# A change to a kernel

A Trainium2 kernel in raw Bass. Each change is traced through the code before it is run; then its result is given, and at the end why.

## The inputs

From the reference program:

~~~python
kernel_name = 'mk_lm_tower_d1_tok_ids1024_r4_02018a'
~~~

The reference program's inputs, by name, type and shape:

~~~text
x: int32 [2, 1024]
L0_tok_W: float32 [50257, 256]
L0_attn_Wqkv_w: float32 [768, 256]
L0_attn_Wqkv_b: float32 [768]
L0_attn_out_w: float32 [256, 256]
L0_attn_out_b: float32 [256]
L0_ffn_w1: float32 [8, 256, 1024]
L0_ffn_w2: float32 [8, 1024, 256]
~~~

## The kernel

This version passes the check below. Parts that the changes do not touch are left out, as marked.

~~~python
from contextlib import ExitStack
import concourse.bass as bass
from concourse import mybir
ACT = mybir.ActivationFunctionType
ALU = mybir.AluOpType
AX = mybir.AxisListType
F32 = mybir.dt.float32
BF16 = mybir.dt.bfloat16
I32 = mybir.dt.int32
P = 128
B = 2
S = 1024
D = 256
HD = 16
NEXP = 8
ROUNDS = 3
HG = 4
GROUPS = D // (HD * HG)
GW = HD * HG
BG = B * GROUPS
STEPS = ROUNDS * BG
TB = S // P
NT = B * TB
KS = 96
KM = 99
EPS = 1e-5
KEY_SCALE = HD ** -0.5
NEG = -10000.0
ROW_LOW = -3.0e38
NAT = []
for _i in range(TB):
    for _c in range(1 if _i < 4 else 2):
        _w = P * (_i + 1) if _i < 4 else (512 if _c == 0 else P * (_i - 3))
        _nh = 4 if _w == 128 else 2 if _w == 256 else 1
        for _h in range(0, HG, _nh):
            NAT.append((_i, _c, list(range(_h, _h + _nh)), 512 * _c, _w, _i < 4 or _c == 1))
NN = len(NAT)
QUADS = []
for _t in range(2):
    for _j in range(4 * (_t + 1)):
        _k = max(0, _j - 4 * _t)
        QUADS.append((_t, _j, 512 - P * _k, P * _k, _j >= 4 * _t))
NQ = len(QUADS)
def head_chunks(w):
    if w > 256:
        return [[0], [1], [2], [3]], 512
    return [[0, 1], [2, 3]], w
CHUNKS_TO = [0]
MASKS_TO = [0]
for _q in QUADS:
    CHUNKS_TO.append(CHUNKS_TO[-1] + len(head_chunks(_q[2])[0]))
    MASKS_TO.append(MASKS_TO[-1] + _q[4])
NC, NM = CHUNKS_TO[-1], MASKS_TO[-1]
RING3 = 3
ORDER = """
    A A
    B B A A B B V
    B A A B max1 V A B B A copy1
    B ctx0 A B A V ctx1
    B A A B V hi A
    B B V B A A rest B V copy0 A A
# ... lines 62 to 69 left out
def plan_step():
    plan, a, v = [], 0, -2
    chunks = iter([("st", qd, c) for qd in range(NQ) for c in range(len(head_chunks(QUADS[qd][2])[0]))])
    for word in ORDER.split():
        if word == "A":
            plan.append(("nat", a))
            a += 1
        elif word == "B":
            plan.append(next(chunks))
        elif word == "V":
            plan.append(("pv", v))
            v += 1
        elif word[-1].isdigit():
            plan.append((word[:-1], int(word[-1])))
        else:
            plan.append((word,))
    return plan
PLAN = plan_step()
NAT_HALF = sum(c[0] < 4 for c in NAT)
def plan_experts():
    order = [("turn", 2), ("turn", 3), ("mul", 2), ("turn", 4), ("mul", 3)]
    for e in range(5, NEXP):
        order += [("turn", e), ("mul", e - 1)]
    order.append(("mul", NEXP - 1))
    plan, c = [], 0
    for kind, e in order:
        for part in range(4):
            plan.append((kind, e, part))
            if order.index((kind, e)) >= 6:
                more = min(NN - c, 1 if kind == "turn" else 2)
                plan += [("nat", k) for k in range(c, c + more)]
                c += more
    plan += [("nat", k) for k in range(c, NN)]
    plan.insert(plan.index(("mul", NEXP - 1, 2)), ("max",))
    return plan
EXPERT_PLAN = plan_experts()
TAIL = [(kind, a) for kind in ("ctx", "out") for a in range(4)]
TAIL_AT = dict(zip((0, 2, 5, 8, 14, 19, 24, 29), range(len(TAIL))))
TAIL_FIRST = len(TAIL)
TAIL += [("norm", 0), ("norm", 1), ("ctx", 4), ("ctx", 5), ("norm", 2), ("norm", 3), ("ffn", 0), ("out", 4), ("out", 5),
         ("ctx", 6), ("ctx", 7), ("ffn", 1), ("out", 6), ("out", 7), ("ffn", 2), ("ffn", 3),
         ("norm", 4), ("norm", 5), ("ffn", 4), ("ffn", 5), ("norm", 6), ("norm", 7), ("ffn", 6), ("ffn", 7)]
TAIL_BANK = [3 + u % 3 if u < TAIL_FIRST else (3, 4, 5, 0, 1, 2)[(u - TAIL_FIRST) % 6] for u in range(len(TAIL))]
TAIL_BY_ACT = [u >= TAIL_FIRST and kind in ("ctx", "norm") for u, (kind, _) in enumerate(TAIL)]
PIECES_Q = (0, 1, 2, 0, 1, 0)
PIECES_K = (0, 0, 0, 1, 1, 2)
LOADS = len(PIECES_Q) + len(PIECES_K) + 1
CWRITES = 3
PROJ_WRITES = 48
WBASE = PROJ_WRITES // 3 * 16
def wait_alone(eng, sem, value, tally):
    eng.wait_ge(sem, value)
    eng.sem_inc(tally, 1)
class Step:
    def __init__(self, i, off):
        self.i, self.off = i, off
        self.n = 3 * i + off
        self.u = off % 3
        self.q = i + off // 3
    def bank(self, per_step, k):
        return (per_step * self.off + k) % RING3
    def add(self, d):
        return Step(self.i, self.off + d)
def over_steps(eng, step):
    step(Step(0, 0), has_ctx=False, has_split=False, has_next=True)
    turns = (STEPS - BG) // 3
    with eng.Fori(0, turns) as i:
        for k in range(3):
            step(Step(i, 1 + k), has_ctx=True, has_split=True, has_next=True)
    step(Step(turns, 1), has_ctx=True, has_split=True, has_next=True)
    with eng.Fori(turns, turns + 2) as i:
        for k in range(3):
            step(Step(i, 2 + k), has_ctx=True, has_split=False, has_next=True)
    step(Step(turns + 2, 2), has_ctx=True, has_split=False, has_next=False)
def layer(nc, x, tok_w, wqkv, bqkv, out_w, out_b, w1, w2, out):
    with ExitStack() as ctx:
        def sb(name, shape, dt):
            return ctx.enter_context(nc.sbuf_tensor(name, shape, dt))
        def sem(name):
            return ctx.enter_context(nc.semaphore(name))
        q_d = nc.dram_tensor("q_parts", [BG, 3, 2, GW, 512], BF16, kind="Internal").ap()
        k_d = nc.dram_tensor("k_parts", [BG, 3, GW, S], BF16, kind="Internal").ap()
        v_d = nc.dram_tensor("v_ones", [BG, P, TB, 2 * GW], F32, kind="Internal").ap()
        c_d = nc.dram_tensor("context", [BG, P, TB * GW], F32, kind="Internal").ap()
        ps = ctx.enter_context(nc.psum_tensor("ps", [P, 8, 512], F32))
        ST_BANK, NAT_BANK, PV_BANK, MISC_BANK = 0, 3, 6, 7
        W_BANK = (MISC_BANK, PV_BANK)
# ... lines 157 to 169 left out
        idx_f = sb("idx_f", [NT, P], F32)
        idx = sb("idx", [P, NT], I32)
        bias_row = sb("bias_row", [4, P], F32)
        bias_p = sb("bias_p", [4, P], F32)
        identf = sb("identf", [P, P], F32)
        identb = sb("identb", [P, P], BF16)
        mask_l = sb("mask_l", [P, P], BF16)
        mask_r = sb("mask_r", [P, P], BF16)
        stats = sb("stats", [P, NT, 6], F32)
        mv = sb("mv", [P, NT, 2], F32)
        var = sb("var", [P, NT], F32)
        std = sb("std", [P, NT], F32)
        rstd = sb("rstd", [P, NT], F32)
        hn = sb("hn", [P, 4, D], F32)
        vt = sb("vt", [P, 4, GROUPS, HG, 2, HD], F32)
        w12 = sb("w12", [P, 2, D], F32)
        work = sb("work", [P, 12288], F32)
        qst = sb("qst", [P, 3, HG * S], BF16)
        kst = sb("kst", [P, 3, HG * S], BF16)
        vst = sb("vst", [P, 3, TB, HG, 2 * HD], F32)
        mx = sb("mx", [P, HG, TB, 2], F32)
        negm = sb("negm", [P, 2, HG * 4], F32)
        mrest = sb("mrest", [P, 2, HG * 4], F32)
        msp = sb("msp", [P, 2, 3, HG * 4], BF16)
        mrow = sb("mrow", [48, 2, P], BF16)
        cT = sb("cT", [P, 2, 512], F32)
        rden = sb("rden", [P, 16], F32)
# ... lines 197 to 203 left out
        w1T = work[:, 8192:12288].rearrange("p (u k n) -> p u k n", u=2, k=8)
# ... lines 205 to 212 left out
        consts, ones_set = sem("consts"), sem("ones_set")
# ... lines 214 to 229 left out
        w_turned, w_evac = sem("w_turned"), sem("w_evac")
        w_mul, w_acc = sem("w_mul"), sem("w_acc")
        stack_in = [sem(f"stack_in{u}") for u in range(3)]
        max_in = [sem(f"max_in{T}") for T in range(2)]
        scratch = [sem(f"scratch{u}") for u in range(3)]
        nat_ready, nat_used = sem("nat_ready"), sem("nat_used")
        max_neg, max_split = sem("max_neg"), sem("max_split")
        max_turned, max_rows = sem("max_turned"), sem("max_rows")
        st_ready, exp_done, mask_done, prob_used = (sem("st_ready"), sem("exp_done"),
                                                    sem("mask_done"), sem("prob_used"))
        pv_copied = sem("pv_copied")
        ctx_turned, den_ready, ctx_ready = sem("ctx_turned"), sem("den_ready"), sem("ctx_ready")
        split_act, split_pool = sem("split_act"), sem("split_pool")
# ... lines 243 to 248 left out
        pool_tally, pe_tally = sem("pool_tally"), sem("pe_tally")
# ... lines 250 to 257 left out
        RING = 6
        def norm_ahead(kind, a, c):
            if kind == "turn" and a == 0:
                return 0
            return c + 1 if kind == "qk" and a == 0 and c < 3 else None
        by_dve = [j[0] == "v" for j in jobs]
        def copied(e, k):
            if by_dve[k]:
                e.wait_ge(job_dve, sum(by_dve[:k + 1]))
            else:
                e.wait_ge(job_act, k + 1 - sum(by_dve[:k + 1]))
        def tail_read(e, u):
            if TAIL_BY_ACT[u]:
                e.wait_ge(tail_act, sum(TAIL_BY_ACT[:u + 1]))
            else:
                e.wait_ge(tail_dve, u + 1 - sum(TAIL_BY_ACT[:u + 1]))
        block = ctx.enter_context(nc.Block())
        @block.sync
        def _(sp):
            sp.dma_start(idx_row[:], x.rearrange("b (k p) -> (b k) p", p=P)).then_inc(in_x, 16)
            sp.dma_start(bias_row[:], bqkv[0:2 * D].rearrange("(m p) -> m p", p=P)).then_inc(in_x, 16)
            for m in range(4):
                for g in range(2):
                    row = m * P + g * GW
                    sp.dma_start(wn[g * GW:(g + 1) * GW, m, :],
                                 wqkv[row:row + GW, :].rearrange("(h d) c -> d h c", h=HG)).then_inc(in_w, 16)
            sp.dma_start(wn[:, 4:6, :], wqkv[2 * D:3 * D, :].rearrange("(m p) c -> p m c", p=P)).then_inc(in_w, 16)
            sp.dma_start(own[:], out_w.rearrange("(m p) c -> p m c", p=P)).then_inc(in_w, 16)
# ... lines 286 to 317 left out
            def context_out(s):
                sp.wait_ge(ctx_ready, 2 * s.n + 2)
                sp.dma_start(c_d[s.n % BG], cn[:].rearrange("p j d h -> p (j d h)")).then_inc(scratch[s.u], 16)
                sp.sem_inc(scratch[s.u], 16 * (CWRITES - 1))
# ... lines 322 to 328 left out
            def step(s, has_ctx, has_split, has_next, has_load=True):
                max_to_stack(s, 1)
                if not has_load and has_next:
                    load_contexts(range(GROUPS), 7, 7, 6)
                if has_load:
                    if has_ctx:
                        sp.wait_ge(prob_used, NQ * s.n)
                        sp.wait_ge(scratch[s.u], WBASE + 16 * CWRITES * (s.q - 1))
                    load(s.add(2))
                if has_ctx:
                    c = s.add(-1)
                    at = c.n % BG
                    if not has_split:
                        sp.wait_ge(scratch[c.u], WBASE + 16 * CWRITES * c.q)
                        context_out(c)
                if has_split:
                    sp.wait_ge(q_rows, 2 * c.n + 1)
                    for a in range(2):
                        sp.dma_start(q_d[at, a].rearrange("T r t -> r T t"),
                                     qT1[a * GW:(a + 1) * GW, :].rearrange("r (T t) -> r T t", T=2)).then_inc(scratch[c.u], 16)
                    sp.wait_ge(q_rows, 2 * c.n + 2)
                    sp.dma_start(q_d[at, 2].rearrange("T r t -> r T t"),
                                 qT2[:].rearrange("r (T t) -> r T t", T=2)).then_inc(scratch[c.u], 16)
                if has_next:
                    max_to_stack(s.add(1), 0)
# ... lines 354 to 367 left out
            for T in range(2):
                sp.wait_ge(ctx_ready, 2 * STEPS - 1 + T)
                sp.dma_start(cx[:, NT - TB + 4 * T:NT - TB + 4 * T + 4, D - GW:D],
                             cn[:, 4 * T:4 * T + 4].rearrange("p j d h -> p j (d h)")).then_inc(ctx_last[T], 16)
# ... lines 372 to 377 left out
        def _(pool):
            count = [0]
            def link(ins):
                count[0] += 1
                ins.then_inc(pchain, 1)
                pool.wait_ge(pchain, count[0])
            link(pool.memset(identf[:], 0.0))
            pool.affine_select(out=identf[:], in_=identf[:], compare_op=ALU.not_equal, fill=1.0,
                               base=0, pattern=[[-1, P]], channel_multiplier=1).then_inc(consts, 1)
            pool.wait_ge(consts, 1)
            pool.tensor_copy(identb[:], identf[:]).then_inc(consts, 1)
            link(pool.memset(mask_l[:], 0.0))
            pool.affine_select(out=mask_l[:], in_=mask_l[:], compare_op=ALU.not_equal, fill=125.0,
                               base=0, pattern=[[-1, P]], channel_multiplier=1).then_inc(consts, 1)
            link(pool.memset(mask_r[:], 0.0))
            pool.affine_select(out=mask_r[:], in_=mask_r[:], compare_op=ALU.is_ge, fill=NEG / 125.0,
                               base=0, pattern=[[-1, P]], channel_multiplier=1).then_inc(consts, 1)
            pool.memset(vt[:], 1.0).then_inc(consts, 1)
            pool.wait_ge(idx_ready, 1)
            for k in range(NT):
                pool.indirect_dma_start(
                    out=h[:, k, :], out_offset=None, in_=tok_w,
                    in_offset=bass.IndirectOffsetOnAxis(ap=idx[:, k:k + 1], axis=0)).then_inc(gathered[k // 4], 16)
            def load_w1(e):
                if e >= 4:
                    pool.wait_ge(w_turned, 4 * (e - 1))
                pool.dma_start(w1b[:, e % 2], w1[e].rearrange("(k p) n -> p k n", p=P)).then_inc(w1_loaded[e % 2], 16)
            def load_w2(e):
                if e >= 4:
                    pool.wait_ge(w_mul, e - 1)
                pool.dma_start(w2b[:, e % 2], w2[e].rearrange("(k p) n -> p k n", p=P)).then_inc(w2_loaded[e % 2], 16)
            pool.wait_ge(w_mul, 2)
            for e in range(2, 4):
                load_w1(e)
                load_w2(e)
            pool.wait_ge(consts, 5)
            for u in range(2):
                pool.memset(kst[KS:KM, u, :], 1.0).then_inc(ones_set, 1)
                pool.wait_ge(ones_set, u + 1)
            pool.wait_ge(hn_ready, 4)
            pool.wait_ge(in_b, 16 * 2)
            pool.tensor_tensor(h[:], h[:], bias_o[:].unsqueeze(1).broadcast_to([P, NT, D]),
                               ALU.add).then_inc(h_biased, 1)
            pool.wait_ge(h_biased, 1)
            for r in range(4):
                pool.wait_ge(part_out[r], 16 * 8)
            pool.memset(kst[KS:KM, 2, :], 1.0).then_inc(ones_set, 1)
            pool.wait_ge(ones_set, 3)
            load_w1(4)
            for e in range(5, NEXP):
                load_w1(e)
                load_w2(e - 1)
            load_w2(NEXP - 1)
            def split_max(s, T):
                done = 8 * s.n + 4 * T
                wait_alone(pool, max_neg, 2 * s.n + T + 1, pool_tally)
                if not (isinstance(s.n, int) and s.n == 0):
                    wait_alone(pool, max_turned, 2 * s.n + T - 1, pool_tally)
                pool.tensor_copy(msp[:, T, 0, :], negm[:, T]).then_inc(max_split, 1)
                wait_alone(pool, max_split, done + 1, pool_tally)
                pool.tensor_tensor(mrest[:, T], negm[:, T], msp[:, T, 0, :], ALU.subtract).then_inc(max_split, 1)
                wait_alone(pool, max_split, done + 2, pool_tally)
                pool.tensor_copy(msp[:, T, 1, :], mrest[:, T]).then_inc(max_split, 1)
                wait_alone(pool, max_split, done + 3, pool_tally)
                pool.tensor_tensor(msp[:, T, 2, :], mrest[:, T], msp[:, T, 1, :], ALU.subtract).then_inc(max_split, 1)
            def step(s, has_ctx, has_split, has_next):
                c = s.add(-1)
                for what, *at in PLAN:
                    if what == "parts" and has_next:
                        split_max(s.add(1), at[0])
                    if what == "st" and QUADS[at[0]][4] and at[1] == len(head_chunks(QUADS[at[0]][2])[0]) - 1:
                        qd = at[0]
                        pitch = head_chunks(QUADS[qd][2])[1]
                        wait_alone(pool, exp_done, NC * s.n + CHUNKS_TO[qd + 1], pool_tally)
                        v = prob[:, qd % 3, 0:HG * pitch].rearrange("p (h c) -> p h c", c=pitch)[:, :, 0:P]
                        pool.affine_select(out=v, in_=v, compare_op=ALU.is_ge, fill=0.0, base=0,
                                           pattern=[[0, HG], [1, P]], channel_multiplier=-1).then_inc(mask_done, 1)
                    if what == "rest" and has_split:
                        wait_alone(pool, split_act, 2 * c.n + 1, pool_tally)
                        pool.tensor_tensor(crest[:], cn[:].rearrange("p j d h -> p j (d h)"), qn[:, :, 0, :],
                                           ALU.subtract).then_inc(split_pool, 1)
                    if what == "low" and has_split:
                        wait_alone(pool, split_act, 2 * c.n + 2, pool_tally)
                        pool.tensor_tensor(qn[:, :, 2, :], crest[:], qn[:, :, 1, :], ALU.subtract).then_inc(split_pool, 1)
            split_max(Step(0, 0), 0)
            split_max(Step(0, 0), 1)
            over_steps(pool, step)
        @block.scalar
        def _(act):
            for e in range(2):
                act.dma_start(w1b[:, e], w1[e].rearrange("(k p) n -> p k n", p=P)).then_inc(w_first[e], 16)
                act.wait_ge(in_w, 16 * 10)
                act.dma_start(w2b[:, e], w2[e].rearrange("(k p) n -> p k n", p=P)).then_inc(w_second[e], 16)
            def w_copies(e, r):
                for k in range(4):
                    act.wait_ge(w_turned, 4 * e + k + 1)
                    act.copy(w1T[:, r, 2 * k:2 * k + 2, :].rearrange("p a n -> p (a n)"),
                             ps[:, (4 * e + k) % 3, :]).then_inc(w_evac, 1)
            def make_mid(x_n):
                act.wait_ge(x_rest, x_n + 1)
                act.copy(parts[x_n % 4][:, 1, :], rs[:, x_n % 3, :]).then_inc(x_mid, 1)
            act.wait_ge(bias_ready, 1)
            x_n = 0
            for k, (kind, a, c) in enumerate(jobs):
# ... lines 482 to 490 left out
                if not by_dve[k]:
# ... lines 492 to 498 left out
                    elif kind == "wqkv":
                        w = 512 if c == 0 else 256
                        act.copy(wT[:, a, 512 * c:512 * c + w], bank[:, 0:w]).then_inc(job_act, 1)
                    elif kind == "wo":
                        act.copy(woT[:].rearrange("p k n -> p (k n)"), bank).then_inc(job_act, 1)
                    else:
                        act.copy(xT[:, :, 256 * a:256 * a + 256],
                                 bank.rearrange("p (k n) -> p k n", k=2)).then_inc(job_act, 1)
                if kind == "qk":
                    copied(act, k)
                    if x_n >= 4:
                        act.wait_ge(part_out[x_n % 4], 32 * (x_n // 4))
                    act.copy(parts[x_n % 4][:, 0, :], xs[:, x_n % 3, :]).then_inc(x_hi, 1)
                    if a >= 1:
                        make_mid(x_n - 1)
                    x_n += 1
                if kind == "v" and a % 2 == 0:
                    make_mid(x_n - 1)
            for e in range(2, NEXP):
                w_copies(e, e % 2)
            def tail_roots(n, count):
                act.wait_ge(e_var, n + count)
                act.activation(std[:, 4 * n:4 * (n + count)], var[:, 4 * n:4 * (n + count)],
                               ACT.Sqrt).then_inc(e_std, count)
            def copy_context(s, T):
                act.wait_ge(prob_used, NQ * s.n + (4 if T == 0 else NQ))
                act.copy(cT[:, T, :], ps[:, PV_BANK, :]).then_inc(pv_copied, 1)
            def copy_max(s, T):
                act.wait_ge(max_turned, 2 * s.n + T + 1)
                if not (isinstance(s.n, int) and s.n == 0):
                    act.wait_ge(max_in[T], 48 * s.n)
                act.copy(mrow[:, T, :], misc_bf[0:48, 0:P]).then_inc(max_rows, 1)
            def exps(s, qd, ci):
                w = QUADS[qd][2]
                chunks, pitch = head_chunks(w)
                if ci == 0 and not (isinstance(s.n, int) and NQ * s.n + qd < 3):
                    act.wait_ge(prob_used, NQ * s.n + qd - 2)
                ch, n = CHUNKS_TO[qd] + ci, len(chunks[ci])
                act.wait_ge(st_ready, NC * s.n + ch + 1)
                src = ps[:, ST_BANK + s.bank(NC, ch), 0:n * w].rearrange("p (h c) -> p h c", c=w)
                first = chunks[ci][0] * pitch
                dst = prob[:, qd % 3, first:first + n * pitch].rearrange("p (h c) -> p h c", c=pitch)[:, :, 0:w]
                act.activation(dst, src, ACT.Exp).then_inc(exp_done, 1)
            def step(s, has_ctx, has_split, has_next):
                c = s.add(-1)
                for what, *at in PLAN:
                    if what == "st":
                        exps(s, *at)
                    if what == "copy" and (at[0] == 0 or has_ctx):
                        copy_context(s if at[0] == 0 else c, at[0])
                    if what == "hi" and has_split:
                        act.wait_ge(ctx_ready, 2 * c.n + 2)
                        act.copy(qn[:, :, 0, :], cn[:].rearrange("p j d h -> p j (d h)")).then_inc(split_act, 1)
                    if what == "mid" and has_split:
                        act.wait_ge(split_pool, 2 * c.n + 1)
                        act.copy(qn[:, :, 1, :], crest[:]).then_inc(split_act, 1)
                    if what == "qt" and has_split:
                        act.wait_ge(q_turned, 2 * s.n - 1 + at[0])
                        if at[0] == 0:
                            act.copy(qT1[:], misc_bf).then_inc(q_rows, 1)
                        else:
                            act.copy(qT2[:], misc_bf[0:GW, :]).then_inc(q_rows, 1)
                    if what == "max" and at[0] == 0 and has_next:
                        copy_max(s.add(1), 0)
                    if what == "max" and at[0] == 1:
                        copy_max(s, 1)
            copy_max(Step(0, 0), 0)
            over_steps(act, step)
            tail_roots(0, 2)
            copy_context(Step(0, STEPS - 1), 1)
            for u in range(TAIL_FIRST, len(TAIL)):
                kind, a = TAIL[u]
                if (kind, a) in (("ctx", 6), ("norm", 6)):
                    tail_roots(2 if kind == "ctx" else 3, 1)
                if TAIL_BY_ACT[u]:
                    act.wait_ge(tail_done, u + 1)
                    act.copy(xT[:, :, 256 * a:256 * a + 256],
                             ps[:, TAIL_BANK[u], :].rearrange("p (k n) -> p k n", k=2)).then_inc(tail_act, 1)
        @block.vector
        def _(dve):
            count = [0]
            def link(ins):
                count[0] += 1
                ins.then_inc(dchain, 1)
                dve.wait_ge(dchain, count[0])
# ... lines 584 to 600 left out
            dve.tensor_copy(bias_p[:].rearrange("m (g d h) -> m g d h", d=HD, h=HG),
                            bias_row[:].rearrange("m (g h d) -> m g d h", h=HG, d=HD)).then_inc(rows_ready, 1)
            dve.wait_ge(rows_turned, 1)
            dve.tensor_copy(idx[:], misc[:, 0:NT]).then_inc(idx_ready, 1)
# ... lines 605 to 620 left out
            def make_low(x_n):
                dve.wait_ge(x_mid, x_n + 1)
                dve.tensor_tensor(parts[x_n % 4][:, 2, :], rs[:, x_n % 3, :], parts[x_n % 4][:, 1, :],
                                  ALU.subtract).then_inc(x_lo, 1)
            def w_add(e, r, first=False):
                dve.wait_ge(w_mul, e + 1)
                if not first:
                    dve.wait_ge(w_acc, e)
                dve.tensor_tensor(w12[:], w12[:], ps[:, W_BANK[r], :].rearrange("p (m n) -> p m n", m=2), ALU.add).then_inc(w_acc, 1)
            x_n = 0
            for k, (kind, a, c) in enumerate(jobs):
                n = norm_ahead(kind, a, c)
                if n is not None:
                    dve.wait_ge(gathered[n], 64)
                    norm_stats(n, var_ready)
                    if n >= 1:
                        dve.wait_ge(job_done, jobs.index(("turn", 2 * n - 1, 0)) + 1)
                    normalise(n, std_ready, hn).then_inc(hn_ready, 1)
                if kind == "turn" and a == 0:
# ... lines 640 to 646 left out
                if kind == "v":
                    if a % 2 == 0:
                        make_low(x_n - 1)
                    dve.wait_ge(job_done, k + 1)
                    for r in range(2):
                        blk = 2 * a + r
                        if blk < 4:
                            dve.wait_ge(consts, 5)
                        else:
                            dve.wait_ge(vt_out[blk % 4], 16 * (blk // 4))
                        last = dve.tensor_tensor(
                            vt[:, blk % 4, :, :, 0, :],
                            ps[:, k % RING, 256 * r:256 * r + 256].rearrange("p (g h d) -> p g h d", g=GROUPS, h=HG),
                            bias_v[:].rearrange("p (g h d) -> p g h d", g=GROUPS, h=HG), ALU.add)
                    last.then_inc(job_dve, 1)
            def row_max(s, c):
                i, half, heads, k0, w, diag = NAT[c]
                dve.wait_ge(nat_ready, NN * s.n + c + 1)
                if c == 0 and not (isinstance(s.n, int) and s.n == 0):
                    dve.wait_ge(max_neg, 2 * s.n)
                src = ps[:, NAT_BANK + s.bank(NN, c), 0:w * len(heads)].rearrange("p (h c) -> p h c", c=w)
                dve.tensor_reduce(mx[:, heads[0]:heads[-1] + 1, i, half], src, AX.X, ALU.max).then_inc(nat_used, 1)
            def finish_max(s, T):
                dve.wait_ge(nat_used, NN * s.n + (NN if T else NAT_HALF))
                if not (isinstance(s.n, int) and s.n == 0):
                    dve.wait_ge(max_split, 8 * s.n + 4 * T - 4)
                dve.tensor_reduce(negm[:, T].rearrange("p (h i) -> p h i", h=HG), mx[:, :, 4 * T:4 * T + 4, :],
                                  AX.X, ALU.max, negate=True).then_inc(max_neg, 1)
            def divide(s, T):
                dve.wait_ge(ctx_turned, 2 * s.n + T + 1)
                tile = misc.rearrange("p (j h c) -> p j h c", j=4, h=HG)
                dve.reciprocal(rden[:].rearrange("p (j h) -> p j h", j=4), tile[:, :, :, HD]).then_inc(den_ready, 1)
                dve.wait_ge(den_ready, 2 * s.n + T + 1)
                if T == 0 and not (isinstance(s.n, int) and s.n == 0):
                    p = s.add(-1)
                    dve.wait_ge(scratch[p.u], WBASE + 16 * CWRITES * (p.q + 1))
                dve.tensor_tensor(
                    cn[:, 4 * T:4 * T + 4].rearrange("p j d h -> p j h d"), tile[:, :, :, 0:HD],
                    rden[:].rearrange("p (j h) -> p j h", j=4).unsqueeze(3).broadcast_to([P, 4, HG, HD]),
                    ALU.mult).then_inc(ctx_ready, 1)
            def tail_unit(u):
                kind, a = TAIL[u]
                if TAIL_BY_ACT[u]:
                    return
                bank = ps[:, TAIL_BANK[u], :].rearrange("p (k n) -> p k n", k=2)
                dve.wait_ge(tail_done, u + 1)
                if kind in ("ctx", "norm"):
                    dve.tensor_copy(xT[:, :, 256 * a:256 * a + 256], bank).then_inc(tail_dve, 1)
                    return
                dve.tensor_tensor(h[:, 2 * a:2 * a + 2, :], h[:, 2 * a:2 * a + 2, :], bank, ALU.add).then_inc(tail_dve, 1)
                if kind == "out":
                    tail_read(dve, u)
                    for k in range(2 * a, 2 * a + 2):
                        last = dve.bn_stats(stats[:, k, :], h[:, k, :])
                    link(last)
                    for k in range(2 * a, 2 * a + 2):
                        last = dve.bn_aggr(mv[:, k, :], stats[:, k, :])
                    link(last)
                    if a % 2 == 1:
                        n = a // 2
                        dve.tensor_scalar_add(var[:, 4 * n:4 * n + 4], mv[:, 4 * n:4 * n + 4, 1], EPS).then_inc(e_var, 1)
            def tail_norm(n):
                normalise(n, e_std, hn2).then_inc(e_hn, 1)
            def step(s, has_ctx, has_split, has_next):
                for what, *at in PLAN:
                    if what == "nat" and not has_next:
                        if at[0] == 0:
                            dve.wait_ge(h_biased, 1)
                        if at[0] in TAIL_AT:
                            tail_unit(TAIL_AT[at[0]])
                    if what == "nat" and has_next:
                        row_max(s.add(1), at[0])
                        if at[0] in (NAT_HALF - 1, NN - 1):
                            finish_max(s.add(1), at[0] // (NN - 1))
                    if what == "ctx" and has_ctx:
                        divide(s.add(-1), at[0])
            for what, at, *part in [u for u in EXPERT_PLAN if u[0] != "max"]:
                if what == "nat":
                    row_max(Step(0, 0), at)
                    if at in (NAT_HALF - 1, NN - 1):
                        finish_max(Step(0, 0), at // (NN - 1))
                if what == "mul" and part[0] == 3:
                    w_add(at, at % 2)
            over_steps(dve, step)
            divide(Step(0, STEPS - 1), 0)
            tail_norm(0)
            divide(Step(0, STEPS - 1), 1)
# ... lines 734 to 739 left out
        def _(pe):
            pe.wait_ge(consts, 1)
            pe.wait_ge(rows_ready, 2)
            pe.transpose(misc[:, 0:NT], idx_f[:], identf[0:NT, 0:NT])
            pe.transpose(misc[:, NT:NT + 4], bias_p[:], identf[0:4, 0:4]).then_inc(rows_turned, 1)
            def turn_w(e, part):
                r = e % 2
                if part == 0:
                    if e < 2:
                        pe.wait_ge(w_first[r], 16)
                    else:
                        pe.wait_ge(w1_loaded[r], 16 * (e // 2))
                if 4 * e + part >= 3:
                    pe.wait_ge(w_evac, 4 * e + part - 2)
                for k in range(2 * part, 2 * part + 2):
                    for kc in range(2):
                        at = 256 * (k % 2) + P * kc
                        last = pe.transpose(ps[:, (4 * e + part) % 3, at:at + P],
                                            w1b[:, r, kc, P * k:P * (k + 1)], identf[:])
                last.then_inc(w_turned, 1)
            def mul_w(e, part):
                r, m, half = e % 2, part // 2, part % 2
                if part == 0:
                    pe.wait_ge(w_evac, 4 * e + 4)
                    if e < 2:
                        pe.wait_ge(w_second[r], 16)
# ... lines 766 to 773 left out
            for k, (kind, a, c) in enumerate(jobs):
                if kind == "turn" and a == 0:
# ... lines 776 to 781 left out
                    for e in range(2):
                        for part in range(4):
                            mul_w(e, part)
                    pe.wait_ge(w_evac, 8)
                if k >= RING:
                    copied(pe, k - RING)
# ... lines 788 to 815 left out
                last.then_inc(job_done, 1)
            for k in range(len(jobs) - RING, len(jobs)):
                copied(pe, k)
            def row_scores(s, c):
                i, half, heads, k0, w, diag = NAT[c]
                if not (isinstance(s.n, int) and NN * s.n + c < 3):
                    pe.wait_ge(nat_used, NN * s.n + c - 2)
                for x_h, a in enumerate(heads):
                    q0 = 2048 * (i // 4) + 512 * a + P * (i % 4)
                    o = ps[:, NAT_BANK + s.bank(NN, c), x_h * w:(x_h + 1) * w]
                    last = pe.matmul(o, qst[0:KS, s.u, q0:q0 + P],
                                     kst[0:KS, s.u, S * a + k0:S * a + k0 + w], start=True, stop=not diag)
                    if diag:
                        last = pe.matmul(o[:, w - P:w], mask_l[:], mask_r[:], start=False, stop=True)
                last.then_inc(nat_ready, 1)
            def key_scores(s, qd, ci):
                T, j, w, off, diag = QUADS[qd]
                chunks, pitch = head_chunks(w)
                ch = CHUNKS_TO[qd] + ci
                if j == 0 and ci == 0:
                    pe.wait_ge(max_in[T], 48 * (s.n + 1))
                if not (isinstance(s.n, int) and NC * s.n + ch < 3):
                    pe.wait_ge(exp_done, NC * s.n + ch - 2)
                for x_h, a in enumerate(chunks[ci]):
                    t0 = 2048 * T + 512 * a + off
                    last = pe.matmul(ps[:, ST_BANK + s.bank(NC, ch), x_h * w:(x_h + 1) * w],
                                     kst[0:KM, s.u, S * a + P * j:S * a + P * (j + 1)],
                                     qst[0:KM, s.u, t0:t0 + w], start=True, stop=True)
                last.then_inc(st_ready, 1)
# ... lines 845 to 856 left out
            def turn_max(s, T):
                wait_alone(pe, max_split, 8 * s.n + 4 * T + 4, pe_tally)
                pe.transpose(misc_bf[0:48, 0:P], msp[:, T].rearrange("p a r -> p (a r)"), identb[:]).then_inc(max_turned, 1)
# ... lines 860 to 881 left out
            def tail_unit(u):
                kind, a = TAIL[u]
                bank = ps[:, TAIL_BANK[u], :]
                before = [v for v in range(u) if TAIL_BANK[v] == TAIL_BANK[u]]
                if before:
                    tail_read(pe, before[-1])
                elif u < TAIL_FIRST:
                    pe.wait_ge(nat_used, NN * STEPS)
                if kind in ("ctx", "norm"):
                    if kind == "norm":
                        pe.wait_ge(e_hn, a // 2 + 1)
                    elif a < 4:
                        pe.wait_ge(ctx_in[0], 16 * GROUPS)
                    else:
                        pe.wait_ge(ctx_in[1], 16 * (GROUPS - 1))
                        pe.wait_ge(ctx_last[(a - 4) // 2], 16)
                    src = cx if kind == "ctx" else hn2
                    for kc in range(2):
                        for r in range(2):
                            last = pe.transpose(bank[:, 256 * kc + P * r:256 * kc + P * (r + 1)],
                                                src[:, 2 * a + r, kc * P:(kc + 1) * P], identf[:])
                else:
                    tail_read(pe, TAIL.index(("ctx" if kind == "out" else "norm", a)))
                    w = woT if kind == "out" else w12
                    for r in range(2):
                        k = 2 * a + r
                        for kc in range(2):
                            last = pe.matmul(bank[:, D * r:D * (r + 1)], xT[:, kc, k * P:(k + 1) * P], w[:, kc, :],
                                             start=(kc == 0), stop=(kc == 1))
                last.then_inc(tail_done, 1)
            def step(s, has_ctx, has_split, has_next):
                nxt, c = s.add(1), s.add(-1)
                for what, *at in PLAN:
                    if what == "nat" and not has_next and at[0] in TAIL_AT:
                        tail_unit(TAIL_AT[at[0]])
                    if what == "nat" and has_next:
                        if at[0] == 0:
                            pe.wait_ge(stack_in[nxt.u], 16 * LOADS * (nxt.q + 1))
                        row_scores(nxt, at[0])
                    if what == "st":
                        key_scores(s, *at)
                    if what == "pv" and (at[0] >= 0 or has_ctx):
                        values(*((s, at[0]) if at[0] >= 0 else (c, NQ + at[0])))
                    if what == "ctx" and has_ctx:
                        turn_context(c, at[0])
                    if what == "qt" and has_split:
                        turn_queries(c, at[0])
                    if what == "max" and at[0] == 0 and has_next:
                        if has_split:
                            pe.wait_ge(q_rows, 2 * s.n)
                        elif has_ctx:
                            pe.wait_ge(ctx_ready, 2 * s.n)
                        else:
                            pe.wait_ge(max_rows, 2)
                        turn_max(nxt, 0)
                    if what == "max" and at[0] == 1:
                        pe.wait_ge(max_rows, 2 * s.n + 1)
                        turn_max(s, 1)
            pe.wait_ge(consts, 5)
            for what, *at in EXPERT_PLAN:
                if what == "turn":
                    turn_w(*at)
                if what == "mul":
                    mul_w(*at)
                if what == "nat":
# ... lines 947 to 949 left out
                if what == "max":
                    pe.wait_ge(w_acc, NEXP - 1)
                    turn_max(Step(0, 0), 0)
            pe.wait_ge(ones_set, 3)
            pe.wait_ge(w_evac, 4 * NEXP)
            pe.wait_ge(w_acc, NEXP)
            over_steps(pe, step)
            last_step = Step(0, STEPS - 1)
# ... lines 958 to 963 left out
def kernel(**inputs):
# ... lines 965 to 971 left out
    for name in names:
        a = np.ascontiguousarray(inputs[name])
        arrays[f"in_{name}"] = a
        args.append(nc.dram_tensor(f"in_{name}", a.shape, mybir.dt.from_np(a.dtype), kind="ExternalInput").ap())
    args.append(nc.dram_tensor("out", (B, S, D), F32, kind="ExternalOutput").ap())
# ... lines 977 to 979 left out
~~~

## The check

Each version is built for the chip and then run in the instruction-level simulator with its race detector on. The run must end, and the outputs must be finite and agree with the reference within bounds. A version can fail by a data race, a semaphore race, a deadlock, NaN or inf, wrong values, a read of memory that it has not written, or a refusal by the build. The simulator fills memory that was never written with NaN and refuses most reads of bytes that still belong to an earlier tile. The race detector takes semaphore waits and drains, with what follows from them, as order. Queue order serves between TensorE's matmuls and transposes, except in the row-tile case below; on another engine it does not order a compute instruction's write after an earlier compute instruction's read, whatever the distance. It also counts as data races, when nothing orders them, two engines on one PSUM bank and 32-partition quadrant, reads included; two matmuls from different row tiles of one tiling mode into one bank and quadrant; and two Pool instructions in which different Q7 cores both read or both write the same 16 partitions, the cores being counted from each operand's start partition. A wait on an engine's compute instruction covers its earlier compute instructions. Most reads of SBUF or PSUM bytes last written under another tensor's name are refused, padding included.

## Change 1, to the kernel above

~~~diff
--- before.py
+++ after.py
@@ -27,14 +27,21 @@
 KEY_SCALE = HD ** -0.5
 NEG = -10000.0
 ROW_LOW = -3.0e38
-NAT = []
-for _i in range(TB):
-    for _c in range(1 if _i < 4 else 2):
-        _w = P * (_i + 1) if _i < 4 else (512 if _c == 0 else P * (_i - 3))
-        _nh = 4 if _w == 128 else 2 if _w == 256 else 1
-        for _h in range(0, HG, _nh):
-            NAT.append((_i, _c, list(range(_h, _h + _nh)), 512 * _c, _w, _i < 4 or _c == 1))
+def row_units(i):
+    units = []
+    for c, w in ((0, min(P * i, 512)), (1, P * i - 512)):
+        if w > 0:
+            nh = 4 if w == 128 else 2 if w == 256 else 1
+            units += [(i, c, list(range(h, h + nh)), 512 * c, w, False) for h in range(0, HG, nh)]
+    return units
+def diagonal(i):
+    return (i, 2, list(range(HG)), P * i, P, True)
+NAT = [diagonal(0), diagonal(1)] + row_units(1) + [diagonal(2), diagonal(3)] + row_units(2) + row_units(3)
+for _i in (4, 6):
+    NAT += [diagonal(_i)] + row_units(_i) + [diagonal(_i + 1)] + row_units(_i + 1)
 NN = len(NAT)
+ND = sum(c[5] for c in NAT)
+DIAG_TO = [sum(c[5] for c in NAT[:k]) for k in range(NN + 1)]
 QUADS = []
 for _t in range(2):
     for _j in range(4 * (_t + 1)):
@@ -52,6 +59,9 @@
     MASKS_TO.append(MASKS_TO[-1] + _q[4])
 NC, NM = CHUNKS_TO[-1], MASKS_TO[-1]
 RING3 = 3
+NAT_HALF = sum(c[0] < 4 for c in NAT)
+DIAG_AT = {min(k + 6, NAT_HALF - 1 if k < NAT_HALF else NN): k for k in range(NN) if NAT[k][5]}
+FIRST_ROWS = next(k for k in range(NN) if not NAT[k][5])
 ORDER = """
     A A
     B B A A B B V
@@ -85,7 +95,6 @@
             plan.append((word,))
     return plan
 PLAN = plan_step()
-NAT_HALF = sum(c[0] < 4 for c in NAT)
 def plan_experts():
     order = [("turn", 2), ("turn", 3), ("mul", 2), ("turn", 4), ("mul", 3)]
     for e in range(5, NEXP):
@@ -100,7 +109,7 @@
                 plan += [("nat", k) for k in range(c, c + more)]
                 c += more
     plan += [("nat", k) for k in range(c, NN)]
-    plan.insert(plan.index(("mul", NEXP - 1, 2)), ("max",))
+    plan.insert(plan.index(("mul", NEXP - 1, 2)), ("max", 0))
     return plan
 EXPERT_PLAN = plan_experts()
 TAIL = [(kind, a) for kind in ("ctx", "out") for a in range(4)]
@@ -173,8 +182,7 @@
         bias_p = sb("bias_p", [4, P], F32)
         identf = sb("identf", [P, P], F32)
         identb = sb("identb", [P, P], BF16)
-        mask_l = sb("mask_l", [P, P], BF16)
-        mask_r = sb("mask_r", [P, P], BF16)
+        dg = sb("dg", [P, 4, HG, P], F32)
         stats = sb("stats", [P, NT, 6], F32)
         mv = sb("mv", [P, NT, 2], F32)
         var = sb("var", [P, NT], F32)
@@ -187,7 +195,7 @@
         qst = sb("qst", [P, 3, HG * S], BF16)
         kst = sb("kst", [P, 3, HG * S], BF16)
         vst = sb("vst", [P, 3, TB, HG, 2 * HD], F32)
-        mx = sb("mx", [P, HG, TB, 2], F32)
+        mx = sb("mx", [P, HG, TB, 3], F32)
         negm = sb("negm", [P, 2, HG * 4], F32)
         mrest = sb("mrest", [P, 2, HG * 4], F32)
         msp = sb("msp", [P, 2, 3, HG * 4], BF16)
@@ -233,6 +241,8 @@
         max_in = [sem(f"max_in{T}") for T in range(2)]
         scratch = [sem(f"scratch{u}") for u in range(3)]
         nat_ready, nat_used = sem("nat_ready"), sem("nat_used")
+        diag_copied, diag_masked = sem("diag_copied"), sem("diag_masked")
+        diag_max = sem("diag_max")
         max_neg, max_split = sem("max_neg"), sem("max_split")
         max_turned, max_rows = sem("max_turned"), sem("max_rows")
         st_ready, exp_done, mask_done, prob_used = (sem("st_ready"), sem("exp_done"),
@@ -386,12 +396,6 @@
                                base=0, pattern=[[-1, P]], channel_multiplier=1).then_inc(consts, 1)
             pool.wait_ge(consts, 1)
             pool.tensor_copy(identb[:], identf[:]).then_inc(consts, 1)
-            link(pool.memset(mask_l[:], 0.0))
-            pool.affine_select(out=mask_l[:], in_=mask_l[:], compare_op=ALU.not_equal, fill=125.0,
-                               base=0, pattern=[[-1, P]], channel_multiplier=1).then_inc(consts, 1)
-            link(pool.memset(mask_r[:], 0.0))
-            pool.affine_select(out=mask_r[:], in_=mask_r[:], compare_op=ALU.is_ge, fill=NEG / 125.0,
-                               base=0, pattern=[[-1, P]], channel_multiplier=1).then_inc(consts, 1)
             pool.memset(vt[:], 1.0).then_inc(consts, 1)
             pool.wait_ge(idx_ready, 1)
             for k in range(NT):
@@ -410,7 +414,7 @@
             for e in range(2, 4):
                 load_w1(e)
                 load_w2(e)
-            pool.wait_ge(consts, 5)
+            pool.wait_ge(consts, 3)
             for u in range(2):
                 pool.memset(kst[KS:KM, u, :], 1.0).then_inc(ones_set, 1)
                 pool.wait_ge(ones_set, u + 1)
@@ -423,11 +427,6 @@
                 pool.wait_ge(part_out[r], 16 * 8)
             pool.memset(kst[KS:KM, 2, :], 1.0).then_inc(ones_set, 1)
             pool.wait_ge(ones_set, 3)
-            load_w1(4)
-            for e in range(5, NEXP):
-                load_w1(e)
-                load_w2(e - 1)
-            load_w2(NEXP - 1)
             def split_max(s, T):
                 done = 8 * s.n + 4 * T
                 wait_alone(pool, max_neg, 2 * s.n + T + 1, pool_tally)
@@ -440,9 +439,16 @@
                 pool.tensor_copy(msp[:, T, 1, :], mrest[:, T]).then_inc(max_split, 1)
                 wait_alone(pool, max_split, done + 3, pool_tally)
                 pool.tensor_tensor(msp[:, T, 2, :], mrest[:, T], msp[:, T, 1, :], ALU.subtract).then_inc(max_split, 1)
+            def mask_diagonal(s, c):
+                d = DIAG_TO[c]
+                wait_alone(pool, diag_copied, ND * s.n + d + 1, pool_tally)
+                pool.affine_select(out=dg[:, d % 4], in_=dg[:, d % 4], compare_op=ALU.is_ge, fill=NEG, base=0,
+                                   pattern=[[0, HG], [-1, P]], channel_multiplier=1).then_inc(diag_masked, 1)
             def step(s, has_ctx, has_split, has_next):
                 c = s.add(-1)
                 for what, *at in PLAN:
+                    if what == "nat" and has_next and NAT[at[0]][5]:
+                        mask_diagonal(s.add(1), at[0])
                     if what == "parts" and has_next:
                         split_max(s.add(1), at[0])
                     if what == "st" and QUADS[at[0]][4] and at[1] == len(head_chunks(QUADS[at[0]][2])[0]) - 1:
@@ -459,7 +465,15 @@
                     if what == "low" and has_split:
                         wait_alone(pool, split_act, 2 * c.n + 2, pool_tally)
                         pool.tensor_tensor(qn[:, :, 2, :], crest[:], qn[:, :, 1, :], ALU.subtract).then_inc(split_pool, 1)
-            split_max(Step(0, 0), 0)
+            for what, at, *part in EXPERT_PLAN:
+                if what == "turn" and part[0] == 3 and at in range(2, NEXP - 2):
+                    load_w1(at + 2)
+                if what == "mul" and part[0] == 3 and at in range(2, NEXP - 2):
+                    load_w2(at + 2)
+                if what == "nat" and NAT[at][5]:
+                    mask_diagonal(Step(0, 0), at)
+                if what == "max":
+                    split_max(Step(0, 0), 0)
             split_max(Step(0, 0), 1)
             over_steps(pool, step)
         @block.scalar
@@ -468,11 +482,13 @@
                 act.dma_start(w1b[:, e], w1[e].rearrange("(k p) n -> p k n", p=P)).then_inc(w_first[e], 16)
                 act.wait_ge(in_w, 16 * 10)
                 act.dma_start(w2b[:, e], w2[e].rearrange("(k p) n -> p k n", p=P)).then_inc(w_second[e], 16)
+            def w_copy(e, r, k):
+                act.wait_ge(w_turned, 4 * e + k + 1)
+                act.copy(w1T[:, r, 2 * k:2 * k + 2, :].rearrange("p a n -> p (a n)"),
+                         ps[:, (4 * e + k) % 3, :]).then_inc(w_evac, 1)
             def w_copies(e, r):
                 for k in range(4):
-                    act.wait_ge(w_turned, 4 * e + k + 1)
-                    act.copy(w1T[:, r, 2 * k:2 * k + 2, :].rearrange("p a n -> p (a n)"),
-                             ps[:, (4 * e + k) % 3, :]).then_inc(w_evac, 1)
+                    w_copy(e, r, k)
             def make_mid(x_n):
                 act.wait_ge(x_rest, x_n + 1)
                 act.copy(parts[x_n % 4][:, 1, :], rs[:, x_n % 3, :]).then_inc(x_mid, 1)
@@ -514,8 +530,6 @@
                     x_n += 1
                 if kind == "v" and a % 2 == 0:
                     make_mid(x_n - 1)
-            for e in range(2, NEXP):
-                w_copies(e, e % 2)
             def tail_roots(n, count):
                 act.wait_ge(e_var, n + count)
                 act.activation(std[:, 4 * n:4 * (n + count)], var[:, 4 * n:4 * (n + count)],
@@ -539,9 +553,17 @@
                 first = chunks[ci][0] * pitch
                 dst = prob[:, qd % 3, first:first + n * pitch].rearrange("p (h c) -> p h c", c=pitch)[:, :, 0:w]
                 act.activation(dst, src, ACT.Exp).then_inc(exp_done, 1)
+            def copy_diagonal(s, c):
+                d = DIAG_TO[c]
+                act.wait_ge(nat_ready, NN * s.n + c + 1)
+                if not (isinstance(s.n, int) and ND * s.n + d < 4):
+                    act.wait_ge(diag_max, ND * s.n + d - 3)
+                act.copy(dg[:, d % 4].rearrange("p h c -> p (h c)"), ps[:, NAT_BANK + s.bank(NN, c), :]).then_inc(diag_copied, 1)
             def step(s, has_ctx, has_split, has_next):
                 c = s.add(-1)
                 for what, *at in PLAN:
+                    if what == "nat" and has_next and NAT[at[0]][5]:
+                        copy_diagonal(s.add(1), at[0])
                     if what == "st":
                         exps(s, *at)
                     if what == "copy" and (at[0] == 0 or has_ctx):
@@ -562,6 +584,11 @@
                         copy_max(s.add(1), 0)
                     if what == "max" and at[0] == 1:
                         copy_max(s, 1)
+            for what, at, *part in EXPERT_PLAN:
+                if what == "turn":
+                    w_copy(at, at % 2, part[0])
+                if what == "nat" and NAT[at][5]:
+                    copy_diagonal(Step(0, 0), at)
             copy_max(Step(0, 0), 0)
             over_steps(act, step)
             tail_roots(0, 2)
@@ -651,7 +678,7 @@
                     for r in range(2):
                         blk = 2 * a + r
                         if blk < 4:
-                            dve.wait_ge(consts, 5)
+                            dve.wait_ge(consts, 3)
                         else:
                             dve.wait_ge(vt_out[blk % 4], 16 * (blk // 4))
                         last = dve.tensor_tensor(
@@ -662,12 +689,24 @@
             def row_max(s, c):
                 i, half, heads, k0, w, diag = NAT[c]
                 dve.wait_ge(nat_ready, NN * s.n + c + 1)
-                if c == 0 and not (isinstance(s.n, int) and s.n == 0):
+                if c == FIRST_ROWS and not (isinstance(s.n, int) and s.n == 0):
                     dve.wait_ge(max_neg, 2 * s.n)
                 src = ps[:, NAT_BANK + s.bank(NN, c), 0:w * len(heads)].rearrange("p (h c) -> p h c", c=w)
                 dve.tensor_reduce(mx[:, heads[0]:heads[-1] + 1, i, half], src, AX.X, ALU.max).then_inc(nat_used, 1)
+            def diagonal_max(s, c):
+                i, d = NAT[c][0], DIAG_TO[c]
+                dve.wait_ge(diag_masked, ND * s.n + d + 1)
+                dve.tensor_reduce(mx[:, :, i, 2], dg[:, d % 4], AX.X, ALU.max).then_inc(diag_max, 1)
+            def rows(s, c):
+                if not NAT[c][5]:
+                    row_max(s, c)
+                if c in DIAG_AT:
+                    diagonal_max(s, DIAG_AT[c])
+                if c in (NAT_HALF - 1, NN - 1):
+                    finish_max(s, c // (NN - 1))
             def finish_max(s, T):
-                dve.wait_ge(nat_used, NN * s.n + (NN if T else NAT_HALF))
+                dve.wait_ge(nat_used, (NN - ND) * s.n + (NN - ND if T else NAT_HALF - DIAG_TO[NAT_HALF]))
+                dve.wait_ge(diag_max, ND * s.n + (ND if T else DIAG_TO[NAT_HALF]))
                 if not (isinstance(s.n, int) and s.n == 0):
                     dve.wait_ge(max_split, 8 * s.n + 4 * T - 4)
                 dve.tensor_reduce(negm[:, T].rearrange("p (h i) -> p h i", h=HG), mx[:, :, 4 * T:4 * T + 4, :],
@@ -715,16 +754,12 @@
                         if at[0] in TAIL_AT:
                             tail_unit(TAIL_AT[at[0]])
                     if what == "nat" and has_next:
-                        row_max(s.add(1), at[0])
-                        if at[0] in (NAT_HALF - 1, NN - 1):
-                            finish_max(s.add(1), at[0] // (NN - 1))
+                        rows(s.add(1), at[0])
                     if what == "ctx" and has_ctx:
                         divide(s.add(-1), at[0])
-            for what, at, *part in [u for u in EXPERT_PLAN if u[0] != "max"]:
+            for what, at, *part in EXPERT_PLAN:
                 if what == "nat":
-                    row_max(Step(0, 0), at)
-                    if at in (NAT_HALF - 1, NN - 1):
-                        finish_max(Step(0, 0), at // (NN - 1))
+                    rows(Step(0, 0), at)
                 if what == "mul" and part[0] == 3:
                     w_add(at, at % 2)
             over_steps(dve, step)
@@ -819,14 +854,16 @@
             def row_scores(s, c):
                 i, half, heads, k0, w, diag = NAT[c]
                 if not (isinstance(s.n, int) and NN * s.n + c < 3):
-                    pe.wait_ge(nat_used, NN * s.n + c - 2)
+                    p, back = (s.n, c - 3) if c >= 3 else (s.n - 1, NN + c - 3)
+                    if NAT[back][5]:
+                        pe.wait_ge(diag_copied, ND * p + DIAG_TO[back + 1])
+                    else:
+                        pe.wait_ge(nat_used, (NN - ND) * p + back + 1 - DIAG_TO[back + 1])
                 for x_h, a in enumerate(heads):
                     q0 = 2048 * (i // 4) + 512 * a + P * (i % 4)
                     o = ps[:, NAT_BANK + s.bank(NN, c), x_h * w:(x_h + 1) * w]
                     last = pe.matmul(o, qst[0:KS, s.u, q0:q0 + P],
-                                     kst[0:KS, s.u, S * a + k0:S * a + k0 + w], start=True, stop=not diag)
-                    if diag:
-                        last = pe.matmul(o[:, w - P:w], mask_l[:], mask_r[:], start=False, stop=True)
+                                     kst[0:KS, s.u, S * a + k0:S * a + k0 + w], start=True, stop=True)
                 last.then_inc(nat_ready, 1)
             def key_scores(s, qd, ci):
                 T, j, w, off, diag = QUADS[qd]
@@ -886,7 +923,8 @@
                 if before:
                     tail_read(pe, before[-1])
                 elif u < TAIL_FIRST:
-                    pe.wait_ge(nat_used, NN * STEPS)
+                    pe.wait_ge(nat_used, (NN - ND) * STEPS)
+                    pe.wait_ge(diag_copied, ND * STEPS)
                 if kind in ("ctx", "norm"):
                     if kind == "norm":
                         pe.wait_ge(e_hn, a // 2 + 1)
@@ -937,7 +975,7 @@
                     if what == "max" and at[0] == 1:
                         pe.wait_ge(max_rows, 2 * s.n + 1)
                         turn_max(s, 1)
-            pe.wait_ge(consts, 5)
+            pe.wait_ge(consts, 3)
             for what, *at in EXPERT_PLAN:
                 if what == "turn":
                     turn_w(*at)
~~~

### Trace

1. The hunks in order.
- `NAT` becomes 4-head diagonal units plus full row units; `ND` and `DIAG_TO` are new. `DIAG_AT` and `FIRST_ROWS` are new, and `NAT_HALF` moves up.
- The plan tuple becomes `("max", 0)`.
- `mask_l` and `mask_r` go. `dg` [P,4,HG,P] F32 comes, and `mx` gets a third slot.
- Semaphores `diag_copied`, `diag_masked` and `diag_max` are new. `consts` ends at 3.
- Pool: loads of experts 4 to 7 move into a walk of `EXPERT_PLAN`, and `mask_diagonal` is added.
- ACT: `w_copy` follows the plan, and `copy_diagonal` is added.
- DVE: `diagonal_max` and `rows` are added, with new counts in `finish_max`.
- PE: `row_scores` waits change, the mask matmul goes, and the tail and `consts` waits change.

2. Unit numbering. Diagonals 0 and 1 are units 0, 1; `row_units(1)` is 2; diagonals 2, 3 are 3, 4; `row_units(2)` is 5, 6; `row_units(3)` is 7 to 10. Then d4=11, rows 12-15, d5=16, rows 17-21, d6=22, rows 23-28, d7=29, rows 30-37. So NN=38, NAT_HALF=11, ND=8, DIAG_TO[11]=4. The old list gave 1+2+4+4=11 and then 5+6+8+8=27, also 38. The "A" words in `ORDER` therefore still match, and `bank(NN, c)` has the same period.

3. Coverage of keys. Row block 5 gets keys 0-511 (slot 0), 512-639 (slot 1) and diagonal 640-767 (slot 2), which is complete. Block 4 has w=0 for c=1, so slot 1 is skipped; block 0 has no row unit. A diagonal unit puts four 128-column results in one bank of 512 fp32, each with `start=True` and nothing accumulating, so cleared bits do no harm.

4. Are the unused `mx` slots defined? `finish_max` reads `mx[:, :, 4*T:4*T+4, :]`, including slot 0 of block 0 and slot 1 of blocks 0 to 4. The old version also read slot 1 of blocks 0 to 3 without a printed writer. The initialising line is left out; `ROW_LOW` has no printed use. This stays open: a fill of the whole tile serves, a fill of only the old holes does not.

5. Mask meaning. The expression with `[[0, HG], [-1, P]]` and multiplier 1 is p-c; `is_ge` keeps c<=p and fills the rest with -10000. The removed pair added 125*(-80) at c>p. Column 0 of the diagonal is always kept, so each row maximum is the same in substance. Copying fp32 PSUM to fp32 `dg` loses nothing.

6. PSUM release. Unit 3 of step 0 reuses unit 0's bank: back=0 is diagonal, so the wait is `diag_copied` >= 1. Unit 5 has back=2: `nat_used` >= 3-2=1, the first row unit. Unit 14 has back=11: `diag_copied` >= 5. Step 1, unit 0 has p=0, back=35: `nat_used` >= 36-8=28, and rows among units 0-35 number 28. Symbolic steps use the same affine form. Every earlier reader of a bank is behind one of these waits, so no collision arises there.

7. Slots of `dg`. Copy d=4 waits `diag_max` >= 1; copy d=7 waits 4. Step 1, d=0 waits 8+0-3=5, covering d=4 of step 0, the previous user of slot 0. The Pool select waits `diag_copied` >= 8n+d+1, DVE waits `diag_masked` of the same count, and `diag_max` comes last. Could ACT overwrite a slot that Pool still writes? No: `diag_max` follows `diag_masked`, so the chain covers both. Every `dg` operand starts at partition 0, so each Q7 core has its own partitions.

8. Where the diagonals are reduced. `DIAG_AT` is 6:0, 7:1, 9:3, 10:4, 17:11, 22:16, 28:22, 35:29, with distinct keys all below 38. At unit 10, `rows` runs row, then d=3, then `finish_max`, which waits `nat_used` >= 30n+7 (rows 2,5,6,7-10) and `diag_max` >= 8n+4. At 37 it waits 30n+30 and 8n+8. Both are reached.

9. Reuse of `mx` on DVE. Queue order does not protect a write after a read. The guard moved to c==2, waiting `max_neg` >= 2n. Units 0 and 1 no longer write `mx`, and the first diagonal write is at 6. The guard precedes every write.

10. Deadlock in the steady plan. At a diagonal position ACT waits for PE, and Pool for ACT, at the same position. DVE waits for Pool at an earlier one; PE waits three units back. ACT's slot wait points at earlier DVE work: unit 4 of the next step needs d=7, reduced at 35. The new edges all go backwards or sideways without a loop. Part of `ORDER` is left out, so the places of "parts" cannot be checked.

11. Expert phase. Units start at ("mul",4): 8 units there, 12 after turn 6, 20 after mul 5, 24 after turn 7, 32 after mul 6, and 38 within mul 7. Pool issues `load_w1(4)` at turn 2 part 3, where `w_turned` >= 12 is met, and turn 4 comes later. `load_w2(6)` is at mul 4 part 3, waiting `w_mul` >= 5, ahead of mul 6. Masks before it need ACT copies of units 0, 1, 3 and 4, which depend only on PE positions already passed. The ranges cover experts 4 to 7 in both loads, replacing all that were removed.

12. `w_copy` in plan order: does `w_evac` come in time? Turn e part k waits for a copy three parts earlier, and mul e for turns already in the plan. ACT's copy of d=4 needs `diag_max` >= 1, from unit 6, which precedes unit 11. `w1T` reuse holds because turn e follows mul e-2 on PE, and matmuls complete in program order as the Trainium skill states in "TensorE: Matmul & The Clock Gate".

13. The ("max",0) place has 36 units before it. Pool's `split_max` needs `max_neg` >= 1 from unit 10. PE first waits `w_acc` >= 7, given by the add after mul 6 part 3. Tuple unpacking works: `part` is touched only for "turn" and "mul".

14. `consts`: identf 1, identb 2, `vt` 3. Printed waits ask 1 or 3. `identb` and `vt` are covered by 3, and the removed masks have no printed reader. Semaphores grow by three. The `kst` memset with its own core numbering still ends with `wait_ge(ones_set, 3)` before later Pool work.

15. Tail. Banks 3-5 are taken after `nat_used` >= 30*24 and `diag_copied` >= 8*24; steps 0 to 23 supply exactly these. With `has_next` false, ACT and Pool skip their new work.

16. Legality and space. ACT may read PSUM and write SBUF, and Pool touches only `dg` in SBUF, so the rule that GpSimd has no PSUM port is kept. Growth is 8192+128-512 bytes per partition; several allocations are left out, so the total cannot be formed.

17. Weighing. No printed line shows a fault. The riskiest new access is the ACT overwrite of `dg[:, d % 4]`, closed by `act.wait_ge(diag_max, ND * s.n + d - 3)`. The remaining doubts are the unseen fill of `mx`, the left-out part of `ORDER` and the space total. The forecast is a pass.

Verdict before the run: it passes the check (chance of passing: 80 in 100).

### Result

The version passed the check. It also gave the right result on a Trainium2 chip.

## Why change 1 passed

A near version deadlocked:

~~~text
DeadlockException: Deadlock detected!
simulate(): machine quiescent with 21 timeline(s) still parked — deadlock:
  core 0 I-184: parked on SemWait { wait: SyncWait { sync_type: semaphore, id: 163, ant_name: Some("max_rows"), wait_mode: sem_ge_imm, wait_value: Some(1), wait_reg: None }, receive_overhead_ns: 0 }
  core 0 I-2139: parked on SemWait { wait: SyncWait { sync_type: semaphore, id: 159, ant_name: Some("diag_max"), wait_mode: sem_ge_imm, wait_value: Some(1), wait_reg: None }, receive_overhead_ns: 8 }
[cut]
~~~

From that version to this one:

~~~diff
--- before.py
+++ after.py
@@ -183,5 +183,5 @@
         identf = sb("identf", [P, P], F32)
         identb = sb("identb", [P, P], BF16)
-        dg = sb("dg", [P, 2, HG, P], F32)
+        dg = sb("dg", [P, 4, HG, P], F32)
         stats = sb("stats", [P, NT, 6], F32)
         mv = sb("mv", [P, NT, 2], F32)
@@ -428,9 +428,4 @@
             pool.memset(kst[KS:KM, 2, :], 1.0).then_inc(ones_set, 1)
             pool.wait_ge(ones_set, 3)
-            load_w1(4)
-            for e in range(5, NEXP):
-                load_w1(e)
-                load_w2(e - 1)
-            load_w2(NEXP - 1)
             def split_max(s, T):
                 done = 8 * s.n + 4 * T
@@ -448,5 +443,5 @@
                 d = DIAG_TO[c]
                 wait_alone(pool, diag_copied, ND * s.n + d + 1, pool_tally)
-                pool.affine_select(out=dg[:, d % 2], in_=dg[:, d % 2], compare_op=ALU.is_ge, fill=NEG, base=0,
+                pool.affine_select(out=dg[:, d % 4], in_=dg[:, d % 4], compare_op=ALU.is_ge, fill=NEG, base=0,
                                    pattern=[[0, HG], [-1, P]], channel_multiplier=1).then_inc(diag_masked, 1)
             def step(s, has_ctx, has_split, has_next):
@@ -471,8 +466,12 @@
                         wait_alone(pool, split_act, 2 * c.n + 2, pool_tally)
                         pool.tensor_tensor(qn[:, :, 2, :], crest[:], qn[:, :, 1, :], ALU.subtract).then_inc(split_pool, 1)
-            for c in range(NN):
-                if NAT[c][5]:
-                    mask_diagonal(Step(0, 0), c)
-                if c == NAT_HALF:
+            for what, at, *part in EXPERT_PLAN:
+                if what == "turn" and part[0] == 3 and at in range(2, NEXP - 2):
+                    load_w1(at + 2)
+                if what == "mul" and part[0] == 3 and at in range(2, NEXP - 2):
+                    load_w2(at + 2)
+                if what == "nat" and NAT[at][5]:
+                    mask_diagonal(Step(0, 0), at)
+                if what == "max":
                     split_max(Step(0, 0), 0)
             split_max(Step(0, 0), 1)
@@ -558,7 +557,7 @@
                 d = DIAG_TO[c]
                 act.wait_ge(nat_ready, NN * s.n + c + 1)
-                if not (isinstance(s.n, int) and ND * s.n + d < 2):
-                    act.wait_ge(diag_max, ND * s.n + d - 1)
-                act.copy(dg[:, d % 2].rearrange("p h c -> p (h c)"), ps[:, NAT_BANK + s.bank(NN, c), :]).then_inc(diag_copied, 1)
+                if not (isinstance(s.n, int) and ND * s.n + d < 4):
+                    act.wait_ge(diag_max, ND * s.n + d - 3)
+                act.copy(dg[:, d % 4].rearrange("p h c -> p (h c)"), ps[:, NAT_BANK + s.bank(NN, c), :]).then_inc(diag_copied, 1)
             def step(s, has_ctx, has_split, has_next):
                 c = s.add(-1)
@@ -698,5 +697,5 @@
                 i, d = NAT[c][0], DIAG_TO[c]
                 dve.wait_ge(diag_masked, ND * s.n + d + 1)
-                dve.tensor_reduce(mx[:, :, i, 2], dg[:, d % 2], AX.X, ALU.max).then_inc(diag_max, 1)
+                dve.tensor_reduce(mx[:, :, i, 2], dg[:, d % 4], AX.X, ALU.max).then_inc(diag_max, 1)
             def rows(s, c):
                 if not NAT[c][5]:
~~~

The riskiest point is a loop between slot reuse in `dg` and the bank ring. `DIAG_AT` reduces diagonal 0 at unit 6, after `row_max` of unit 6. PE's unit 6 reuses unit 3's bank and waits `diag_copied` >= 3. With two slots, ACT's third copy waits `diag_max` >= 1, the value in the message. DVE can give it only after PE's unit 6, so the loop closes.

With four slots the first such wait is at d=4, unit 11, also for `diag_max` >= 1. PE's unit 6 has passed by then. The later waits of the expert phase are for values 2, 3 and 4, made at units 7, 9 and 10.

A second loop stood in the near version. Pool ran `load_w2(NEXP - 1)`, waiting `w_mul` >= 6, before any mask. Even with four slots, DVE without a mask would stop after `row_max` of unit 6. PE would then stop at unit 10, in turn 6, before mul 5 can raise `w_mul` to 6. Walking `EXPERT_PLAN` puts the masks of units 0, 1, 3 and 4 ahead of `load_w2(6)` and `load_w2(7)`. Four slots with the old load order were not run.

The rule comes from the code: each engine follows its own program order, and a wait must not need work behind itself. I-2139 is ACT's third copy, since no other wait in the near version asks `diag_max` for the value 1; the `max_rows` wait follows from the stall. The given chip result was right.

The trace in hindsight. The forecast was right. Steps 6, 8, 10 and 12 decided it: PE's unit 6 needs unit 3's copy, diagonal 0 is reduced at unit 6, and the first slot wait is at unit 11. Step 11 closed the Pool loads. Step 17 ranked overwriting `dg` as the riskiest access and did not name how narrowly the ring avoids a deadlock; two slots would have closed the loop. Step 4 rested on the left-out initialisation of `mx`, step 10 on left-out lines of `ORDER`, and step 16 on left-out allocations. The pass settles these three doubts for this version.

To carry over. When a consumer is delayed by a fixed number of units and a new ring of slots guards its producer, run the first slot wait against the bank-ring wait and the unit where the slot is freed. Check too that no earlier queued wait on the masking engine needs work that those masks hold up.
